# A change to a kernel

A Trainium2 kernel in raw Bass. Each change is traced through the code before it is run; then its result is given, and at the end why.

## The kernel

This version passes the check below. Parts that the changes do not touch are left out, as marked.

~~~python
from contextlib import ExitStack
import concourse.bass as bass
from concourse import mybir
F32 = mybir.dt.float32
F16 = mybir.dt.float16
I32 = mybir.dt.int32
U32 = mybir.dt.uint32
ACT = mybir.ActivationFunctionType
ALU = mybir.AluOpType
AX = mybir.AxisListType.X
P = 128
D = 256
C = D // P
HEADS, HD = 16, 16
# ... lines 15 to 23 left out
def gated_flamingo(nc, a, out):
    T = a["x"].shape[0]
    NT = T // P
    CTX = a["ctxT"].shape[1]
    NB = 8
    TB = T // NB
    SB_ = CTX // NB
    KT = CTX // P
    EI = a["dn0"].shape[1]
    EG = 2 * EI
# ... lines 34 to 40 left out
    TOPK = (2, 4)
    NG = tuple(((T * TOPK[l] + E[l] * (P - 1)) // P + 1) // 2 for l in range(2))
    NS = tuple(2 * n for n in NG)
    PK = tuple(D + E[l] for l in range(2))
    HW = 16.0
    xw = [nc.dram_tensor(f"token_table_{l}", [T + P, PK[l]], F32, kind="Internal").ap() for l in range(2)]
    ys = [nc.dram_tensor(f"slot_table_{l}", [NS[l] * P, D], F32, kind="Internal").ap() for l in range(2)]
    with ExitStack() as ctx:
# ... lines 49 to 70 left out
        EXP_COLS = 16 * (2 * C * EG + 2 * 2 * D)
        region = sb("region", [P, EXP_COLS], F16)
        reg32 = region[:, :].bitcast(F32)
        half = EXP_COLS // 2
        GU = (region[:, half:half + 8 * 4 * EG // 1].rearrange("p (e h c n) -> p e h c n", e=8, h=2, c=C),
              region[:, 0:16 * 4 * EG].rearrange("p (e h c n) -> p e h c n", e=16, h=2, c=C))
        DN = (region[0:EC, half + 8 * 4 * EG:EXP_COLS].rearrange("p (e h c n) -> p e h c n", e=8, h=2, c=2),
              region[0:EC, 16 * 4 * EG:EXP_COLS].rearrange("p (e h c n) -> p e h c n", e=16, h=2, c=2))
        sgu = sb("sgu", [P, 2, C, SG], F16)
        sdn = sb("sdn", [P, 2, SFULL + 1, D], F16)
        stg = sb("stg", [P, 4, 2 * EG])
        xnT = sb("xnT", [P, 2, C, T], F16)
# ... lines 83 to 106 left out
        low32 = reg32[:, 6144:half // 2].rearrange("p (r n) -> p r n", n=512)
        lg = sb("lg", [P, NT, 17])
        bgh = lg[0:1, :, :].rearrange("p t e -> p (t e)")[:, 0:D].bitcast(F16).rearrange("p (h n) -> p h n", h=2)
        bg = reg32[0:1, 5700:5700 + D]
# ... lines 111 to 118 left out
        ids = sb("ids", [P, max(NS)], U32)
        place = sb("place", [P, 4, NT], U32)
        idf32 = w0_as_f32[:, 2400:2400 + max(NS)]
# ... lines 122 to 129 left out
        texp = sb("texp", [1, max(NS)], I32)
        tile_e = sb("tile_e", [P, P], F16)
        texpf = sb("texpf", [P, max(NS)])
# ... lines 133 to 158 left out
        def at_least(eng, s, base, n):
            if isinstance(base, int) and base + n <= 0:
                return
            assert isinstance(base, int) or n > 0, "a wait on a register's value has to be positive"
# ... lines 163 to 173 left out
        w0f, w1f, ctxf = reg32[:, 0:2560], reg32[:, 2560:4608], reg32[:, 4608:5632]
# ... lines 175 to 177 left out
        rwf = [reg32[:, 5632:5632 + C * 9], reg32[:, 5664:5664 + C * 17]]
        def inside(base, s, lo, hi):
            return not isinstance(base, int) or lo <= base + s < hi
        def bc(ap, n):
            return ap.unsqueeze(len(ap.shape)).broadcast_to(list(ap.shape) + [n])
        kv_ps = sem("kv_ps"); kv_parts = sem("kv_parts"); kv_k = sem("kv_k"); kv_kh = sem("kv_kh")
        kv_kl = sem("kv_kl"); sum_ps = sem("sum_ps"); sum_f = sem("sum_f"); sum_hi = sem("sum_hi")
        nm_ready = sem("nm_ready"); rows_ready = sem("rows_ready")
        a_xn = sem("a_xn"); a_xT = sem("a_xT"); a_xh = sem("a_xh"); a_xl = sem("a_xl"); a_qg = sem("a_qg")
        a_act = sem("a_act"); a_phi = sem("a_phi"); a_phih = sem("a_phih"); a_phil = sem("a_phil")
        a_nd = sem("a_nd"); a_og = sem("a_og"); a_ogT = sem("a_ogT"); a_ogh = sem("a_ogh")
        a_ogl = sem("a_ogl"); a_out = sem("a_out"); a_x = sem("a_x")
        la_e, la_r, la_phi, la_att, la_og = (low32[:, i] for i in range(5))
        la_t = (low32[:, 5], low32[:, 6])
        la_z = sm[:, 0:2, :]
        la_x = [(wkh[:, 2 * u], wkh[:, 2 * u + 1]) for u in range(2)]
        la_ph, la_pl, la_oh, la_ol = (wkh[:, 4 + i] for i in range(4))
        def stats(*tiles):
            nc.vector.drain()
            for n, t in enumerate(tiles):
                nc.vector.bn_stats(bst[:, n, :], x_sb[:, t, :])
            nc.vector.drain()
            for n, t in enumerate(tiles):
                nc.vector.bn_aggr(mv[:, t, :], bst[:, n, :])
        def stats_end(first, end):
            nc.vector.drain()
            nc.vector.tensor_scalar(ve[:, first:end], mv[:, first:end, 1], LN_EPS, None, ALU.add).then_inc(stats_ready, 1)
        EARLY = LATE = 4
        STATS_STEPS = (4, 8, 14)
        def mm3(out_, lhs, rhs, more=False, begun=False):
            for c in range(C):
                for n, (i, j) in enumerate(HL):
                    last = nc.tensor.matmul(out_, lhs(i, c), rhs(j, c), start=(c == 0 and n == 0 and not begun),
                                            stop=(c == C - 1 and n == 2 and not more))
            return last
        def bias_row(out_, row):
            for h in range(2):
                last = nc.tensor.matmul(out_, ones_h[0:1, :], row[0:1, h, :], start=False, stop=(h == 1))
            return last
        KSH = SFULL + 1
        BLK = T // 512
        NSH = BLK * KSH
        HALF = KSH
        HR = 4
        def both(name, *first):
            s = sem(name)
            return Count(s, 0), Count(s, first[0])
        r_xn = both("r_xn", NT // 2)
        r_xT = both("r_xT", NT // 2)
        r_xh = both("r_xh", NT // 2)
        r_xl = both("r_xl", NT // 2)
        r_lg = both("r_lg", NT // 2)
        r_lgc = both("r_lgc", NT // 2)
        r_xd = both("r_xd", NT // 2)
        r_nm = both("r_nm", 1)
        r_shift = both("r_shift", 1)
        r_exp = both("r_exp", 1)
        r_sel = both("r_sel", 1)
        r_wd = both("r_wd", 1)
        r_count = both("r_count", 1)
        r_past = both("r_past", 1)
        r_texp = both("r_texp", 1)
        r_slots = both("r_slots", 1)
        r_rows = both("r_rows", TOPK[0])
        r_list = both("r_list", 1)
        r_numbers = both("r_numbers", 1)
        r_ids = both("r_ids", 1)
        r_place = both("r_place", 1)
        r_tiles = both("r_tiles", 1)
        stored = both("stored", 16 * (NT // 2))
        wstored = both("wstored", 32)
        s_gu = both("s_gu", NSH)
        s_silu = both("s_silu", NSH)
        s_h = both("s_h", NSH)
        s_hh = both("s_hh", NSH)
        s_hl = both("s_hl", NSH)
        s_d = both("s_d", NSH)
        s_accr = both("s_accr", BLK)
        e_xT = both("e_xT", NG[0])
        e_xh = both("e_xh", NG[0])
        e_xl = both("e_xl", NG[0])
        e_gu = both("e_gu", NG[0])
        e_silu = both("e_silu", NG[0])
        e_h = both("e_h", NG[0])
        e_hT = both("e_hT", NG[0])
        e_hh = both("e_hh", NG[0])
        e_hl = both("e_hl", NG[0])
# ... lines 265 to 274 stand in the diff
        onehot_r = xnf_flat.bitcast(F16).rearrange("p (k r t) -> p k r t", k=4, t=NT)
        onehot_c = [w0_as_f32.bitcast(F16)[:, 0:TOPK[l] * NT * NS[l]].rearrange("p (k j t) -> p k j t", k=TOPK[l], t=NT)
                    for l in range(2)]
        numbers = [w.rearrange("p (r t) -> p r t", t=NT) for w in
                   (region[:, half - 5120:half - 5120 + P * NT], ctxT[:, :, :, :].rearrange("p h c n -> p (h c n)"))]
        yb = [w0_as_f32[:, 512 * u:512 * (u + 1)] for u in range(2)]
        expert_of = [w0_as_f32[:, 1024:1024 + NS[l] * E[l]].rearrange("p (j e) -> p j e", e=E[l]) for l in range(2)]
# ... lines 282 to 288 stand in the diff
        wv = [sm[:, 12 + u, 0:2] for u in range(2)]
        wtmp = [bst2[:, u, :, :] for u in range(2)]
        def token_rows(ap, t, n, cols):
            r = t * P + (P if t >= NT // 2 else 0)
            return ap[r:r + n * P, cols].rearrange("(n p) d -> p n d", p=P)
        CHOICES = 2
        LIST_STEP = tuple(CHOICES + k + 4 for k in TOPK)
        FIRST_STEPS = tuple(max(HALF + 2, n + 1) for n in LIST_STEP)
        def route_pe(pe, l):
            n = E[l] + 1
            for j in range(NT // 2 + 1):
                if j < NT // 2:
                    at_least(pe, r_xn[l], 0, j + 1)
                    at_least(pe, r_xd[l], 0, j + 1)
                    at_least(pe, r_xl[l], 0, j - 1)
                    for c in range(C):
                        for i in range(2):
                            last = nc.tensor.transpose(PS[:, j % 2, c * TB + i * P:c * TB + (i + 1) * P],
                                                       xnf[:, 2 * j + i, c * P:(c + 1) * P], idf[:, :])
                    last.then_inc(r_xT[l].sem, 1)
                if j >= 1:
                    at_least(pe, r_xl[l], 0, j)
                    at_least(pe, r_lgc[l], 0, j - 2)
                    for i in range(2):
                        t = 2 * (j - 1) + i
                        last = mm3(PS[:, 2 + (j - 1) % 2, i * n:(i + 1) * n], lambda i, c: xnT[:, i, c, t * P:(t + 1) * P],
                                   lambda j, c: rw[l][:, j, c, :])
                    last.then_inc(r_lg[l].sem, 1)
        def counts_pe(pe, l):
            at_least(pe, r_sel[l], 0, 1)
            cnt = PS[:, 6, 0:(NT + 1) * E[l]]
            nc.tensor.matmul(cnt, tri[:, :], selm[:, :, 0:E[l]], start=True, stop=False, skip_group_check=True)
            for t in range(NT):
                last = nc.tensor.matmul(PS[:, 6, (t + 1) * E[l]:(NT + 1) * E[l]], ones_h[:, :],
                                        selm[:, t:t + 1, 0:E[l]].broadcast_to([P, NT - t, E[l]]),
                                        start=False, stop=(t == NT - 1), skip_group_check=True)
            last.then_inc(r_count[l].sem, 1)
        def list_pe(pe, l, k):
            at_least(pe, r_rows[l], 0, k + 1)
            for t in range(NT):
                last = nc.tensor.matmul(PS[:, 7, k * NS[l]:(k + 1) * NS[l]], onehot_r[:, k, :, t], onehot_c[l][:, k, :, t],
                                        start=(k == 0 and t == 0), stop=(t == NT - 1), skip_group_check=True)
            if k == TOPK[l] - 1:
                last.then_inc(r_list[l].sem, 1)
        def tiles_pe(pe, l):
            at_least(pe, r_past[l], 0, 1)
            nc.tensor.matmul(PS[:, 6, 288:288 + NS[l]], tile_e[:, :], idh[:, 0:NS[l]], start=True, stop=True,
                             skip_group_check=True).then_inc(r_texp[l].sem, 1)
        def route_act(act, l):
            act.wait_ge(rstd_ready, 2 + 3 * l)
            at_least(act, r_nm[l], 0, 1)
            for j in range(NT // 2 + 1):
                if j < NT // 2:
                    t = 2 * j
                    nc.scalar.activation(xnf[:, t, :], x_sb[:, t, :], ACT.Identity, bias=nmr[:, t:t + 1],
                                         scale=rstd[:, t:t + 1]).then_inc(r_xn[l].sem, 1)
                if j >= 1:
                    at_least(act, r_xT[l], 0, j)
                    nc.scalar.activation(xnT[:, 0, :, (j - 1) * TB:j * TB],
                                         PS[:, (j - 1) % 2, :].rearrange("p (c n) -> p c n", c=C), ACT.Copy).then_inc(r_xh[l].sem, 1)
        def softmax_act(act, l):
            at_least(act, r_shift[l], 0, 1)
            nc.scalar.activation(ex[:, :, 0:E[l]], ex[:, :, 0:E[l]], ACT.Exp)
            nc.scalar.activation(sm[:, 1, :], lg[:, :, E[l]], ACT.Exp, scale=-1.0).then_inc(r_exp[l].sem, 1)
        def route_dve(dve, l):
            n = E[l]
            dve.wait_ge(rstd_ready, 2 + 3 * l)
            nc.vector.scalar_tensor_tensor(nmr[:, :], mv[:, :, 0], -1.0, rstd[:, :], ALU.mult, ALU.mult)\
                .then_inc(r_nm[l].sem, 1)
            def normalise(t):
                nc.vector.tensor_scalar(xnf[:, t, :], x_sb[:, t, :], mv[:, t, 0:1], rstd[:, t:t + 1],
                                        ALU.subtract, ALU.mult).then_inc(r_xd[l].sem, 1)
            normalise(1)
            for j in range(NT // 2 + 1):
                if j + 1 < NT // 2:
                    normalise(2 * j + 3)
                if j < NT // 2:
                    at_least(dve, r_xh[l], 0, j + 1)
                    nc.vector.tensor_tensor(xnT[:, 1, :, j * TB:(j + 1) * TB], PS[:, j % 2, :].rearrange("p (c n) -> p c n", c=C),
                                            xnT[:, 0, :, j * TB:(j + 1) * TB], ALU.subtract).then_inc(r_xl[l].sem, 1)
# ... lines 369 to 373 left out
        def choose_dve(dve, l, k):
            n, M = E[l], NT * E[l]
            hot = w0_as_f32[:, 0:TOPK[l] * M].rearrange("p (k t e) -> p k t e", k=TOPK[l], e=n)
# ... lines 377 to 393 left out
            if k == TOPK[l] - 1:
                dve.drain()
                nc.vector.tensor_scalar(selm[:, 0:NT, 0:n], left, -1.5e38, None, ALU.is_lt).then_inc(r_sel[l].sem, 1)
        def best_dve(dve, step):
            n, k_ = E[1], TOPK[1]
# ... lines 399 to 417 left out
        def best_slots(dve):
            n, k_ = E[1], TOPK[1]
# ... lines 420 to 447 left out
        def bases_dve(dve, l):
# ... lines 449 to 465 left out
            nc.vector.tensor_scalar(sm[:, 7, 0:n], sm[:, 5, 0:n], float(T // 2), pio[:, 0:1], ALU.add, ALU.is_le)
# ... lines 467 to 470 left out
        def tiles_dve(dve, l):
            at_least(dve, r_texp[l], 0, 1)
            found = PS[:, 6, 288:288 + NS[l]]
            nc.vector.tensor_copy(texp[:, 0:NS[l]], found[0:1, :]).then_inc(r_tiles[l].sem, 1)
            nc.vector.tensor_copy(texpf[:, 0:NS[l]], found)
        def slots_dve(dve, l):
            n, M, k_ = E[l], NT * E[l], TOPK[l]
# ... lines 478 to 499 left out
        def rows_dve(dve, l, k):
# ... lines 501 to 506 left out
            nc.vector.tensor_tensor(onehot_c[l][:, k], numbers[l][:, 0:NS[l], :], of_tokens(slotc, NS[l]), ALU.is_equal)
            nc.vector.tensor_tensor(onehot_r[:, k], numbers[l], of_tokens(slotk, P), ALU.is_equal)
            dve.drain()
            nc.vector.tensor_tensor(onehot_c[l][:, k], onehot_c[l][:, k], of_tokens(slotm, NS[l]), ALU.mult)\
                .then_inc(r_rows[l].sem, 1)
        def list_dve(dve, l):
            k_, n = TOPK[l], NS[l]
# ... lines 514 to 531 left out
        def route_part_dve(dve, l, s):
            k_ = TOPK[l]
# ... lines 534 to 550 left out
        def route_part_pe(pe, l, s):
            k_ = TOPK[l]
# ... lines 553 to 568 left out
        def zero_fill(sp, l):
            sp.dma_start(xw[l][T // 2:T // 2 + P, :], zero[:, 0:PK[l]]).then_inc(zeroed[l], 16)
        ZERO_PARTS = 16
        def zero_slots(sp, n):
            tiles = NS[1] // ZERO_PARTS
            sp.dma_start(ys[1][n * tiles * P:(n + 1) * tiles * P, :].rearrange("(n p) d -> n p d", p=P),
                         xw[1][T // 2:T // 2 + P, 0:D].unsqueeze(0).broadcast_to([tiles, P, D])).then_inc(table_zeroed, 16)
# ... lines 576 to 587 left out
        def ffn_pool(pl, l):
            def gather(g):
                at_least(pl, e_h[l], 0, g + 1 - XR)
                for n in range(2):
                    nc.gpsimd.indirect_dma_start(xg[l][:, 2 * (g % XR) + n, :], None, xw[l][:, :],
                                                 bass.IndirectOffsetOnAxis(ap=ids[:, 2 * g + n:2 * g + n + 1], axis=0))\
                        .then_inc(e_ld[l][g % XR].sem, 16)
# ... lines 595 to 616 left out
        def gather_rows(pl, l, t, slots=None):
            r = t % CR[l]
            at_least(pl, c_used[l], 0, t + 1 - CR[l])
            for k in slots or range(TOPK[l]):
                nc.gpsimd.indirect_dma_start(yr[l][r][:, k, :], None, ys[l][:, :],
                                             bass.IndirectOffsetOnAxis(ap=place[:, k, t:t + 1], axis=0))\
                    .then_inc(c_ld[l][r].sem, 16)
# ... lines 624 to 627 left out
        def ffn_pe(pe, l):
# ... lines 629 to 635 left out
            def shared_down(s):
# ... lines 637 to 641 left out
                first = shared_sums(l, s)
                for i in range(4):
                    for n, (h, j) in enumerate(HL):
                        last = nc.tensor.matmul(PS[:, first + i // 2, i % 2 * D:(i % 2 + 1) * D],
# ... lines 646 to 662 left out
            def transposes(base, s):
                at_least(pe, e_ld[l][s % XR], base * 8, 32 * (s // XR + 1))
                for n in range(2):
                    for c in range(C):
                        last = nc.tensor.transpose(PS[:, 4 + s % 2, (2 * n + c) * P:(2 * n + c + 1) * P],
                                                   xg[l][:, 2 * (s % XR) + n, c * P:(c + 1) * P], idf[:, :])
                last.then_inc(e_xT[l].sem, 1)
            def experts(base, s):
                j = slice(2 * (base + s), 2 * (base + s) + 2) if isinstance(base, int) else bass.ds(base * 2 + 2 * s, 2)
                return nc.values_load_multi_w_load_instructions(
                    texp[0:1, j], [mybir.EngineType.PE], min_val=0, max_val=E[l] - 1,
                    skip_runtime_bounds_check_because="the table's entries are clamped to E - 1 where it is written")[1]
            def group(base, s):
# ... lines 676 to 678 left out
                if inside(base, s, 0, NG[l]):
                    e = experts(base, s)
                    at_least(pe, e_xl[l], base, s + 1)
                    for n in range(2):
                        last = mm3(PS[:, 2 * u + n, 0:EG], lambda i, c: wkh[:, 2 * u + i, (2 * n + c) * P:(2 * n + c + 1) * P],
# ... lines 684 to 693 left out
                if inside(base, s, 2, NG[l] + 2):
                    e = experts(base, s - 2)
# ... lines 696 to 702 left out
            steps(pe, NG[l] + 2, XR, XR, 3, group)
# ... lines 704 to 713 left out
        def ffn_act(act, l):
# ... lines 715 to 736 left out
            def group(base, s):
# ... lines 738 to 740 left out
                if inside(base, s, 0, NG[l]):
                    at_least(act, e_gu[l], base, s + 1)
                    at_least(act, e_h[l], base, s - 1)
                    nc.scalar.activation(wk1[:, u, 0:EG].rearrange("p (n i) -> p n i", n=2), PS[:, 2 * u:2 * u + 2, 0:EI],
# ... lines 745 to 759 left out
        def ffn_dve(dve, l):
            n_ = E[l]
            def shared_out(b):
                at_least(dve, s_d[l], 0, (b + 1) * KSH)
                dve.drain()
                first = shared_sums(l, b * KSH)
                for i in range(4):
                    t = 4 * b + i
                    last = nc.vector.scalar_tensor_tensor(x_sb[:, t, :], PS[:, first + i // 2, i % 2 * D:(i % 2 + 1) * D],
                                                          sgate[:, t:t + 1], x_sb[:, t, :], ALU.mult, ALU.add)
                last.then_inc(s_accr[l].sem, 1)
            def combine(t):
                r = t % CR[l]
                at_least(dve, c_ld[l][r], 0, 16 * TOPK[l] * (t // CR[l] + 1))
# ... lines 774 to 804 left out
            def low_x(base, s):
# ... lines 806 to 809 left out
                v, r = s % 2, 2 * (s % XR)
# ... lines 811 to 814 left out
            def group(base, s):
# ... lines 816 to 818 left out
                if inside(base, s, 0, NG[l]):
                    at_least(dve, e_silu[l], base, s + 1)
                    for n in range(2):
                        last = nc.vector.scalar_tensor_tensor(wk1[:, 2 + u, n * EI:(n + 1) * EI], PS[:, 2 * u + n, EI:EG],
# ... lines 823 to 835 left out
            steps(dve, NG[l] + 2, XR, XR, 3, group)
# ... lines 837 to 994 left out
        def deviations_dve(dve, n, first, end):
            dve.wait_ge(rstd_ready, n)
            nc.vector.scalar_tensor_tensor(nmr[:, first:end], mv[:, first:end, 0], -1.0, rstd[:, first:end],
# ... lines 998 to 1266 left out
        GU_EARLY = half // (4 * EG)
# ... lines 1268 to 1283 left out
        def staged(n):
            rows, src = items[n][:2]
            _, c_, w_ = src.shape
            return stg[0:rows, n % 4, 0:c_ * w_].rearrange("p (c n) -> p c n", n=w_)
# ... lines 1288 to 1292 left out
        def split_part(pl, n, part):
            rows, src, hi, lo = items[n]
# ... lines 1295 to 1311 left out
        def split_turn(s):
            free = [r for r in range(NQ) if rows_step(r) is None and all(query_step(r, j) is None for j in (7, 8, 9, 10))]
            turns = 3 * (len(items) - BEFORE_KEYS)
            assert turns <= len(free)
# ... lines 1316 to 1319 left out
        def split_high(act, n):
            rows, src, hi, lo = items[n]
# ... lines 1322 to 1330 left out
        def split_low(pl, n):
            rows, src, hi, lo = items[n]
# ... lines 1333 to 1338 left out
        def split_items(pl, first, end):
            for n in range(first, end):
# ... lines 1341 to 1343 left out
        def _(sp):
# ... lines 1345 to 1363 left out
            def load(slot, rounds, src, cols, rows=P):
                at_least(sp, stg_split[slot], *rounds)
                sp.dma_start(stg[0:rows, slot, 0:cols].rearrange("p (c n) -> p c n", n=src.shape[-1]), src)\
# ... lines 1367 to 1375 left out
            def two_experts(base, s):
                for k in range(2):
# ... lines 1378 to 1380 left out
                    load(2 * k, (base, 2 + s), ge.rearrange("(c p) n -> p c n", c=C), 2 * EG)
# ... lines 1382 to 1399 left out
        def split_on_pool(pl, slot, seen, cols, hi, lo, rows=P):
            pl.wait_ge(stg_loaded[slot], seen)
            w = stg[0:rows, slot, 0:cols]
# ... lines 1403 to 1421 left out
        def split_experts0(pl, first, end):
            for e in range(first, end):
                k, seen = e % 2, 16 * (3 + e // 2)
                split_on_pool(pl, 2 * k, seen, 2 * EG, GU[0][:, e, 0].rearrange("p c n -> p (c n)"),
# ... lines 1426 to 1432 left out
        def keys_pool(pl, j):
# ... lines 1434 to 1436 left out
            rows = [k_rows[2 * j + i].rearrange("p (h i d) -> p h i d", i=4, d=HD) for i in range(2)]
            pl.wait_ge(p_kf, j + 1)
            for i in range(2):
                nc.gpsimd.memset(rows[i][:, :, 3, :], 0.0)
# ... lines 1441 to 1449 left out
            for i in range(2):
                for n in (0, 1):
                    nc.gpsimd.tensor_scalar(rows[i][:, :, n, :], k4[:, i], 1.0, 0.0, ALU.mult, ALU.add)
            pl.drain()
            for i in range(2):
                last = nc.gpsimd.tensor_tensor(rows[i][:, :, 2, :], k4[:, i], rows[i][:, :, 0, :], ALU.subtract)
# ... lines 1456 to 1531 left out
        def _(pl):
# ... lines 1533 to 1541 left out
            for i in range(2):
                nc.gpsimd.iota(whole[:, IO + i * NT // 2:IO + (i + 1) * NT // 2], pattern=[[P, NT // 2]], base=i * (T // 2 + P) - T // 2,
                               channel_multiplier=1)
            nc.gpsimd.iota(whole[:, IO + NT:IO + NT + 1], pattern=[[0, 1]], base=T // 2, channel_multiplier=1)
# ... lines 1546 to 1575 left out
            def inverse_deviation(n, first=0, end=NT):
                pl.wait_ge(stats_ready, n + 1)
                nc.gpsimd.tensor_tensor(rstd[:, first:end], ve[:, first:end], mhalf[:, first:end],
# ... lines 1579 to 1589 left out
            for t in range(CR[1]):
                gather_rows(pl, 1, t, (3, 2, 1))
            needed_rows(pl, 1)
            for t in range(CR[1]):
                gather_rows(pl, 1, t, (0,))
            for t in range(CR[1], NT):
# ... lines 1596 to 1908 left out
def laid_out(inputs):
# ... lines 1910 to 1913 left out
    n["ctxT"] = v["ctx_2048"].reshape(-1, v["ctx_2048"].shape[-1]).T
    n["wa0"] = np.concatenate([v["L0_xattn_Wq"].T, v["L0_xattn_Wg"].T, v["L0_xattn_Wkv"].T, v["L0_xattn_Wo"].T], 1)
    n["wa1"] = np.concatenate([v["L1_xattn_Wq"], v["L1_xattn_Wkv"], v["L1_xattn_Wp"]], 1)
    n["rw0"] = np.concatenate([v["L0_ffn_router_w"].T, v["L0_ffn_shared_gate_w"][:, None]], 1)
    n["rw1"] = np.concatenate([v["L1_ffn_router_w"].T, v["L1_ffn_se_gate_w"].T], 1)
# ... lines 1919 to 1922 left out
    for l, (g, u, d) in enumerate(((v["L0_ffn_sw_gate"], v["L0_ffn_sw_up"], v["L0_ffn_sw_down"]),
                                   (v["L1_ffn_shared_gate_w"].T, v["L1_ffn_shared_up_w"].T, v["L1_ffn_shared_down_w"].T))):
# ... lines 1925 to 1930 left out
    n["bvT"] = bv.reshape(2, 128).T
# ... lines 1932 to 1946 left out
~~~

## The check

Each version is built for the chip and then run in the instruction-level simulator with its race detector on. The run must end, and the outputs must be finite and agree with the reference within bounds. A version can fail by a data race, a semaphore race, a deadlock, NaN or inf, wrong values, a read of memory that it has not written, or a refusal by the build. The simulator fills memory that was never written with NaN and refuses most reads of bytes that still belong to an earlier tile. The race detector takes semaphore waits and drains, with what follows from them, as order. Queue order serves between TensorE's matmuls and transposes, except in the row-tile case below; on another engine it does not order a compute instruction's write after an earlier compute instruction's read, whatever the distance. It also counts as data races, when nothing orders them, two engines on one PSUM bank and 32-partition quadrant, reads included; two matmuls from different row tiles of one tiling mode into one bank and quadrant; and two Pool instructions in which different Q7 cores both read or both write the same 16 partitions, the cores being counted from each operand's start partition. A wait on an engine's compute instruction covers its earlier compute instructions. Most reads of SBUF or PSUM bytes last written under another tensor's name are refused, padding included.

## Change 1, to the kernel above

~~~diff
--- before.py
+++ after.py
@@ -265,10 +265,10 @@
         e_d = both("e_d", NG[0])
         e_y = both("e_y", NG[0])
         XR = 4
-        CR = (4, 4)
+        CR = (4, 8)
         e_ld = list(zip(*(both(f"e_ld{u}", 32 * len(range(u, NG[0], XR))) for u in range(XR))))
         e_st = list(zip(*(both(f"e_st{u}", 16 * len(range(u, NG[0], 2))) for u in range(2))))
-        c_ld = list(zip(*(both(f"c_ld{r}", 16 * TOPK[0] * len(range(r, NT, CR[0]))) for r in range(max(CR)))))
+        c_ld = list(zip(*(both(f"c_ld{r}", 16 * TOPK[0] * len(range(r, NT, CR[0])) * (r < CR[0])) for r in range(max(CR)))))
         c_used = both("c_used", NT)
         xnf_flat = xnf[:, :, :].rearrange("p t d -> p (t d)")
         xg = [xnf_flat[:, 0:2 * XR * PK[l]].rearrange("p (r d) -> p r d", d=PK[l]) for l in range(2)]
@@ -282,7 +282,11 @@
         stg_flat = stg[:, :, :].rearrange("p s n -> p (s n)")
         wqp32 = wqp[:, :, :, :].rearrange("p h c n -> p (h c n)").bitcast(F32)
         rows_at = ([xnf_flat[:, r * 2 * D:(r + 1) * 2 * D] for r in range(CR[0])],
-                   [stg_flat[:, 0:4 * D], stg_flat[:, 4 * D:8 * D], wqp32, xnf_flat[:, 12 * D:16 * D]])
+                   [stg_flat[:, 0:4 * D], stg_flat[:, 4 * D:8 * D], wqp32, xnf_flat[:, 12 * D:16 * D]]
+                   + [reg32[:, 4 * D * r:4 * D * (r + 1)] for r in range(4)])
+        experts_over = -(-4 * 4 * D // (2 * EG))
+        assert (T * TOPK[1] + (P - 1) * experts_over) // P <= NS[1] - 2 * XR, \
+            "the last groups, those whose x rows are still to be taken when all are fetched, are of none of the first experts"
         yr = [[w.rearrange("p (k d) -> p k d", d=D) for w in rows_at[l]] for l in range(2)]
         past_ready = sem("past_ready")
         table_zeroed = sem("table_zeroed")
~~~

### Trace

1. Inventory.
- Hunk 1: `CR` becomes (4, 8). This sets layer 1's `r = t % CR[l]`, the `c_used` wait, and the two `range(CR[1])` gather loops. `c_ld` grows from 4 to 8 semaphores, with the layer 1 base multiplied by `(r < CR[0])`.
- Hunk 2: `rows_at[1]` gains four views, `reg32[:, 1024*r:1024*(r+1)]` for r = 0..3. `experts_over` and an assertion are added.

2. Sizes. `xnf` used to 16*D and `numbers` with P*NT are consistent with NT = 16, T = 2048. EG is not printed. `low32[:, 6]` needs 7*512 columns after 6144, and half//2 = 16*EG + 4096, so EG >= 352. EG = 384 is taken as a trial, with E[1] = 16 as in `e=16`. Then NG[1] = ((8192 + 16*127)//128 + 1)//2 = 40 and NS[1] = 80.

3. Can the build stop at the assertion? One expert takes 4*EG fp16 = 768 fp32 columns, so experts_over = ceil(4096/768) = 6. (8192 + 127*6)//128 = 69, against 80 - 8 = 72. It holds. With EG = 512 it is 4 experts and 67. It holds there too.

4. Are the lists long enough? `rows_at[1]` has 4 + 4 = 8 entries, and `c_ld` has 8 pairs. `rows_at[0]` keeps 4, and layer 0 indexes only t % 4. Each new view is 1024 columns, rearranged as 4 by 256, inside `region`, with no new allocation.

5. Semaphore bases. For r = 0..3 layer 0 adds 16*2*4 = 128, matching four gathers of two slots. For r = 4..7 the factor is 0, and layer 0 never increments those. Layer 1 at r = 5 gathers t = 5 (64) and t = 13 (128). `combine(5)` waits 16*4*1 = 64 and `combine(13)` waits 128. The counts close.

6. Could round two fill round one's count? `gather_rows` for t = 8 waits for `c_used` at 8+1-8 = 1, so t = 0 has been combined first. For t = 15 it waits 8. In the prologue, (3, 2, 1) gives 48 and (0,) gives 16, both belonging to the same wait of 64. No mixture arises. The `c_used` increment lies in left-out lines; its existing total is NT, independent of CR.

7. Who else owns reg32 columns 0..4095? `GU[1]` starts at region column 0, so the new rows cover gate/up weights of layer 1 experts 0..5, the last partly. `DN[1]` begins at 16*4*EG, beyond 8192 fp16. `GU[0]` and `DN[0]` lie above half. `w0f` and `w1f` belong to the early attention setup. `low32` begins at 6144, `rwf` at 5632, `bg` at 5700, all outside.

8. Does the DMA overwrite weights still needed by PE? The final x gather, g = 39, has `at_least(pl, e_h[l], 0, g + 1 - XR)`, which is 36. DVE's h for group 35 follows `e_silu` >= 36, ACT follows `e_gu` >= 36, and PE's gate/up matmuls increment that. Hence groups 0..35 have finished reading `GU[1]`. Groups 36..39 remain, tiles 72..79. `DN[1]` reads do not touch the new rows.

9. Can tiles 72..79 name experts 0..5? Six experts padded to whole tiles use at most 69 tiles, provided tiles run in expert order. The assertion's message states that design and the cumulative `sm[:, 5]` compare fits it, though the table's construction is partly left out. Unused entries are clamped to E - 1, thus 15. Remaining gate/up reads start at or above expert 6, column 4608, past 4095. PE matmuls use the actual register `e`, so no access overlaps.

10. Are the weights' own writes ordered before the row gathers? PE consumed layer 1 weights after their splits, and Pool's `e_h` wait follows PE. Experts no group reads could rest on left-out lines, but several thousand assignments make an empty expert unlikely.

11. Rows 4..7 of the prologue now gather slots 3, 2, 1 before `needed_rows(pl, 1)`. Might those `ys` rows still be unstored? `best_slots` and the preceding waits (lines 1579-1589) are left out. Any wait limited to the first four token tiles is not visible, so this stays a residual risk. All slots for t >= 8 follow `needed_rows`, as t >= 4 did.

12. Names and reads: the views are bitcasts of `region`, so the tensor name is the same. Each gather fills D columns of every partition before `combine` reads it after the full 64. DVE reads fp32 SBUF, which is legal.

13. Weighing. No printed line gives a failure. The riskiest access is the gather into `GU[1]` while PE still has four groups; the `e_h` wait of 36 with the 69 <= 72 bound closes it. The residual risk is a race in the early slot gathers. A pass is forecast.

Verdict before the run: it passes the check (chance of passing: 72 in 100).

### Result

The version passed the check. It also gave the right result on a Trainium2 chip.

## Why change 1 passed

A near version deadlocked:

~~~text
DeadlockException: Deadlock detected!
simulate(): machine quiescent with 6 timeline(s) still parked — deadlock:
  Core 0: DVE waits for PL, PL waits for DVE.
  The program has branches, so an instruction said to be still to come may never run.
  Core 0: DVE is stuck at I-6888 (TensorTensor, kernel.py:780): c_ld4 (Sem212) is 64 and must be >= 160. PL I-2311 (DMACopy, kernel.py:625) would add 16, but comes 1 instruction after I-2310, where PL is stuck; 3 more instructions would add to it.
[cut]
~~~

From that version to this one:

~~~diff
--- before.py
+++ after.py
@@ -269,5 +269,5 @@
         e_ld = list(zip(*(both(f"e_ld{u}", 32 * len(range(u, NG[0], XR))) for u in range(XR))))
         e_st = list(zip(*(both(f"e_st{u}", 16 * len(range(u, NG[0], 2))) for u in range(2))))
-        c_ld = list(zip(*(both(f"c_ld{r}", 16 * TOPK[0] * len(range(r, NT, CR[0]))) for r in range(max(CR)))))
+        c_ld = list(zip(*(both(f"c_ld{r}", 16 * TOPK[0] * len(range(r, NT, CR[0])) * (r < CR[0])) for r in range(max(CR)))))
         c_used = both("c_used", NT)
         xnf_flat = xnf[:, :, :].rearrange("p t d -> p (t d)")
~~~

The easiest place to break was the layer 1 base of `c_ld`. `combine(t)` waits for that base plus `16 * TOPK[l] * (t // CR[l] + 1)`, and the base must equal what layer 0 really added. Layer 0 has `CR[0]` = 4, so it never touches semaphores 4 to 7. The factor `(r < CR[0])` makes their base 0.

Without the factor, `c_ld4` gets 16 * 2 * len(range(4, 16, 4)) = 96, and `combine(4)` waits for 96 + 64 = 160. The message shows exactly this: 64 reached, 160 needed. The four DMAs still to come are likely those of t = 12, with Pool held at `at_least(pl, c_used[l], 0, t + 1 - CR[l])` for a fifth combine that DVE cannot finish.

The other risk is gathering into `reg32` columns 0 to 4095 while TensorE still reads `GU[1]`. For the last x gather, the `e_h` wait is 39 + 1 - 4 = 36, leaving tiles 72 to 79. The assertion bounds the tiles of the overwritten experts by 69 <= 72 if EG is 384, a value not printed. Counts and bound come from the code; the deadlock from the message.

The trace in hindsight. The forecast was right. Step 5 decided it: base 0 for r = 4..7, then waits of 64 and 128. The near version's 160 confirms that base and fits NT = 16. Steps 8 and 9 close the overlap with the weights. Step 2 guessed EG = 384; step 9 rested partly on the unseen table of tiles. Step 10 left an expert without any group to likelihood, and step 11 left the early slot gathers to lines left out. The passing run found no race there on the tested inputs; an input with an empty expert is not run.

To carry over. When a ring of buffers grows for one layer only and its semaphores are shared, recompute each semaphore's base from what the earlier layer really increments. For rings laid over weights, check also which groups still read them when the first gather goes out.
